# A change to a kernel

A Trainium2 kernel in raw Bass. Each change is traced through the code before it is run; then its result is given, and at the end why.

## The inputs

The reference program's inputs, by name, type and shape:

~~~text
x: float32 [3125, 128]
src: int32 [100000]
dst: int32 [100000]
edge_attr_64: float32 [100000, 64]
edge_weight: float32 [100000]
node_vec: float32 [3125]
L0_gnn_W_fc: float32 [8, 128, 16]
L0_gnn_a_l: float32 [8, 16]
L0_gnn_a_r: float32 [8, 16]
L0_gnn_ln_gamma: float32 [128]
L0_gnn_ln_beta: float32 [128]
L0_gnn_W1: float32 [128, 512]
L0_gnn_b1: float32 [512]
L0_gnn_W2: float32 [512, 128]
L0_gnn_b2: float32 [128]
L1_gnn_Wt: float32 [1, 64]
L1_gnn_bt: float32 [64]
L1_gnn_Wq1: float32 [128, 128]
L1_gnn_bq1: float32 [128]
L1_gnn_Wk1: float32 [128, 128]
L1_gnn_bk1: float32 [128]
L1_gnn_Wv1: float32 [128, 128]
L1_gnn_bv1: float32 [128]
L1_gnn_We1: float32 [128, 128]
L1_gnn_Wskip1: float32 [128, 128]
L1_gnn_bskip1: float32 [128]
L1_gnn_Wq2: float32 [128, 128]
L1_gnn_bq2: float32 [128]
L1_gnn_Wk2: float32 [128, 128]
L1_gnn_bk2: float32 [128]
L1_gnn_Wv2: float32 [128, 128]
L1_gnn_bv2: float32 [128]
L1_gnn_We2: float32 [128, 128]
L1_gnn_Wskip2: float32 [128, 128]
L1_gnn_bskip2: float32 [128]
L2_gnn_Wq: float32 [128, 128]
L2_gnn_bq: float32 [128]
L2_gnn_Wk: float32 [128, 128]
L2_gnn_bk: float32 [128]
L2_gnn_Wv: float32 [128, 128]
L2_gnn_bv: float32 [128]
L2_gnn_Wr: float32 [128, 128]
L2_gnn_br: float32 [128]
L3_gnn_Wl1: float32 [128, 128]
L3_gnn_Wr1: float32 [128, 128]
L3_gnn_att1: float32 [8, 16]
L3_gnn_b1: float32 [128]
L3_gnn_g1: float32 [128]
L3_gnn_be1: float32 [128]
L3_gnn_Wl2: float32 [128, 128]
L3_gnn_Wr2: float32 [128, 128]
L3_gnn_att2: float32 [8, 16]
L3_gnn_b2: float32 [128]
L3_gnn_g2: float32 [128]
L3_gnn_be2: float32 [128]
~~~

## The kernel

This version passes the check below. Parts that the changes do not touch are left out, as marked.

~~~python
from contextlib import ExitStack
import numpy as np
import concourse.bass as bass
from concourse import mybir
F32 = mybir.dt.float32
I32 = mybir.dt.int32
BF16 = mybir.dt.bfloat16
ALU = mybir.AluOpType
ACT = mybir.ActivationFunctionType
AX = mybir.AxisListType
P = 128
D = 128
G = 8
HALF = G // 2
SLOTS = 4
CHUNKS = 4
FIRST_CHUNK = 4
FAR = -1.0e38
TINY = 1.0e-9
EPS = 1.0e-5
MAGIC = 12582912.0
TWO_PI_HIGH = 6.28125
TWO_PI_LOW = float(2 * np.pi - 6.28125)
def bc(ap, shape):
    return ap.to_broadcast(shape)
class Plan:
    def __init__(self, nc, ctx, x, src, edge_attr):
# ... lines 28 to 31 left out
        self.TT = self.NG * G
        self.TB = -(-self.TT // P)
        self.NB = -(-self.N // P)
# ... lines 35 to 38 left out
        def sb(name, shape, dt=F32):
            return ctx.enter_context(nc.sbuf_tensor(name, shape, dt))
        def dram(name, shape):
            return nc.dram_tensor(name, shape, F32, kind="Internal").ap()
        NB, TB, NP, TT = self.NB, self.TB, self.NP, self.TT
        self.banks = [ctx.enter_context(nc.psum_tensor(f"bank{b}", [P, 512], F32)) for b in range(8)]
# ... lines 45 to 67 left out
        self.compact_i = sb("compact_i", [P, NB], I32)
        self.dl_tab = dram("dl_tab", [TB * P, self.DL_W])
        self.neg_tab = dram("neg_tab", [TB * P, 2 * P])
        self.row_tab = dram("row_tab", [2 * TB * P])
        self.gat_tab = dram("gat_tab", [NP, D + 16])
        self.kv_tab = dram("kv_tab", [NP, 2 * D])
        self.xl_tab = dram("xl_tab", [NP, D])
        self.q_tab = dram("q_tab", [NP + P, D])
        self.er_tab = dram("er_tab", [NP + P, 8])
        self.attr_tab = dram("attr_tab", [self.NG * P, G * P])
        self.part_tab = {H: dram(f"part_tab{H}", [TT * P, D + 2 * H]) for H in (8, 4)}
def wait(eng, sem, value):
    if isinstance(value, int) and value <= 0:
        return
    eng.wait_ge(sem, value)
def settle(eng, passed):
    eng.sem_inc(passed, 1)
class Stage:
    def __init__(self, nc, shared):
        self.nc, self.shared, self.used = nc, shared, {}
        shared["stages"] += 1
        self.number = shared["stages"]
        self.free = shared["sets"][self.number % 2]
        self.left = shared["left"]
    def __call__(self, name):
        if name not in self.used:
            if len(self.used) == len(self.free):
                self.free.append(self.nc.alloc_semaphore(f"stage_semaphore_{self.number % 2}_{len(self.free)}"))
            self.used[name] = self.free[len(self.used)]
        return self.used[name]
    def clear_last(self, pe):
        for s in self.left:
            pe.sem_clear(s)
    def indirect(self, name):
        return self.nc.alloc_semaphore(self.name(name))
    def lasting(self, name):
        known = self.shared["lasting"]
        if name not in known:
            known[name] = [self.nc.alloc_semaphore(name), 0]
        known[name][1] += 1
        return known[name][0], known[name][1] - 1
    def name(self, name):
        return f"s{self.number}_{name}"
    def tensor(self, ctx, name, shape, dt=F32):
        return ctx.enter_context(self.nc.sbuf_tensor(self.name(name), shape, dt))
    def close(self):
        self.shared["left"] = list(self.used.values())
def chain(eng, sem):
    count = [0]
    def link(ins):
        count[0] += 1
        ins.then_inc(sem, 1)
        eng.wait_ge(sem, count[0])
    return link
def setup_graph(nc, pl, sems, x, src, dst, edge_weight, node_vec):
    sem = Stage(nc, sems)
    TB, NB = pl.TB, pl.NB
    E = pl.E
# ... lines 126 to 129 left out
    with ExitStack() as ctx:
        def sb(name, shape, dt=F32):
            return sem.tensor(ctx, name, shape, dt)
# ... lines 133 to 146 left out
        lr_last = sb("lr_last", [P, TB])
# ... lines 148 to 154 left out
        tile_id = sb("tile_id", [P, TB])
        tile_last = sb("tile_last", [P, TB])
# ... lines 157 to 175 left out
        lr_end = sb("lr_end", [P, NB])
# ... lines 177 to 179 left out
        te = sb("te", [P, NB])
        tmp = sb("tmp", [P, NB])
        node_id = sb("node_id", [P, NB])
        before = sb("before", [P, NB])
# ... lines 184 to 189 left out
        tables, marks, rows = sem("tables_stored"), sem("marks_stored"), sem("rows_stored")
# ... lines 191 to 204 left out
        with nc.Block() as block:
            @block.sync
            def _(sp):
                def load_tiles(tile, flat):
                    n = 0
                    if whole_blocks:
# ... lines 211 to 232 left out
                sp.dma_start(pl.node_vec_sb[:, 0:full], node_vec[0:full * P].rearrange("(b p) -> p b", p=P),
                             allow_slow_non_contiguous=True).then_inc(small_loaded, 16)
                sp.dma_start(pl.node_vec_sb[0:pl.N - full * P, full:full + 1],
                             node_vec[full * P:pl.N].rearrange("(p b) -> p b", b=1),
                             allow_slow_non_contiguous=True).then_inc(small_loaded, 16)
                sp.wait_ge(zero_done, 1)
                sp.dma_start(pl.q_tab[pl.NP:pl.NP + P, :], zeros[:, :]).then_inc(zeroed, 16)
# ... lines 240 to 243 left out
                sp.wait_ge(rows_copied, 1)
                sp.dma_start(pl.row_tab.rearrange("(k p) -> k p", p=P), tile_rows_t[:, :]).then_inc(rows, 16)
                sp.wait_ge(rows, 16)
                n = TB * P
                sp.dma_start(pl.whole_row[:, :], pl.row_tab[0:n].partition_broadcast(P)).then_inc(row_loaded, 16)
# ... lines 249 to 282 left out
            def _(act):
                act.wait_ge(made, 16)
                act.activation(node_row, node_row_i, ACT.Copy).then_inc(node_row_ready, 1)
            @block.vector
            def _(v):
# ... lines 288 to 324 left out
                v.tensor_scalar(neg[:, :, P:2 * P], last_in_tile[:, :, :], FAR, None, ALU.mult)
                v.tensor_scalar(lr_last[:, :], rank1[:, :, P - 1], -1.0, None, ALU.add).then_inc(last_ready, 1)
                link(v.tensor_scalar(dl[:, :, P:2 * P], rank1[:, :, :], -1.0, None, ALU.add))
                v.wait_ge(shifted, 2)
# ... lines 329 to 336 left out
                link(v.tensor_tensor_scan(running[:, :], ones_row[:, 0:TB], totals[:, :], 0.0, ALU.mult, ALU.add))
                link(v.tensor_tensor(running[:, :], running[:, :], totals[:, :], ALU.subtract))
                link(v.tensor_tensor(window[:, :], running[:, :], ps[2][:, 0:TB], ALU.add))
                link(v.tensor_tensor(window[:, :], window[:, :], start[:, :, 0], ALU.add))
                v.tensor_scalar(tile_rows[:, TB:2 * TB], window[:, :], -1.0, None, ALU.add)
                link(v.tensor_scalar(whole[:, :], lr_last[:, :], 0.0, None, ALU.is_equal))
                link(v.tensor_scalar(prev_dst[:, :], start[:, :, 0], -1.0, 1.0, ALU.mult, ALU.add))
                v.tensor_scalar(pl.goes_on_pen[:, :], prev_dst[:, :], -FAR, FAR, ALU.mult, ALU.add)
                v.tensor_tensor(tile_rows[:, 0:TB], whole[:, :], prev_dst[:, :], ALU.mult).then_inc(rows_ready, 1)
                v.wait_ge(ended_summed, 1)
                v.tensor_copy(tb_i[:, :], ps[6][:, 256:256 + NB]).then_inc(tb_ready, 1)
                v.tensor_copy(tb_f[:, :], ps[6][:, 256:256 + NB])
                link(v.tensor_scalar(tile_id[:, :], node_id[:, 0:TB], float(P), None, ALU.mult))
                link(v.tensor_tensor(tile_last[:, :], tile_id[:, :], lr_last[:, :], ALU.add))
                link(v.tensor_scalar(tile_last[:, :], tile_last[:, :], float(pl.TT * P - 1), None, ALU.min))
                v.tensor_copy(pl.tile_last_i[:, :], tile_last[:, :])
                v.wait_ge(rows_turned, 1)
                v.tensor_copy(tile_rows_t[:, :], ps[3][0:2 * TB, 0:P]).then_inc(rows_copied, 1)
                for n, out in enumerate((pl.src_col, pl.rank_col, pl.last_col, pl.weight_col)):
                    for half in range(2):
                        v.wait_ge(turned, 2 * n + half + 1)
                        lo, hi = (0, 4) if half == 0 else (4, TB)
                        v.tensor_copy(out[:, lo * P:hi * P], ps[4 + half][:, 0:(hi - lo) * P]).then_inc(turned_used, 1)
                v.wait_ge(row_loaded, 32)
                v.tensor_copy(pl.window_i[:, :], window_f[:, :])
                v.tensor_scalar(pl.whole_pen[:, :], pl.whole_row[:, :], -FAR, FAR, ALU.mult, ALU.add)
                for half, (lo, hi) in enumerate(halves):
# ... lines 364 to 368 left out
                    link(v.tensor_tensor(hit[:, h, :], bc(pl.iota_free[:, :].unsqueeze(1), [P, n, P]),
                                         bc(pe_pos[:, h].unsqueeze(2), [P, n, P]), ALU.is_equal))
                    link(v.tensor_tensor(hit[:, h, :], hit[:, h, :], found[:, h, P:2 * P], ALU.mult))
                    link(v.tensor_reduce(lr_sel[:, h], hit[:, h, :], AX.X, ALU.add))
                v.scalar_tensor_tensor(row_end[:, :], tb_f[:, :], float(P), cnt[:, :], ALU.mult, ALU.add
                                       ).then_inc(end_ready, 1)
                v.wait_ge(end_shifted, 1)
                link(v.tensor_copy(row_start[:, :], ps[6][:, 0:NB]))
                link(v.tensor_tensor(row_start[:, 1:NB], row_start[:, 1:NB], ps[6][:, 64:64 + NB - 1], ALU.add))
                v.tensor_tensor(pl.has_edges[:, :], row_end[:, :], row_start[:, :], ALU.is_gt).then_inc(has_ready, 1)
                v.wait_ge(has_ready, 1)
                link(v.tensor_scalar(at_edge[:, :], cnt[:, :], 0.0, None, ALU.is_equal))
                link(v.tensor_tensor(te[:, :], tb_f[:, :], at_edge[:, :], ALU.subtract))
                link(v.tensor_scalar(te[:, :], te[:, :], 0.0, None, ALU.max))
                link(v.tensor_tensor(lr_end[:, :], at_edge[:, :], found[:, :, 2 * P], ALU.mult))
                link(v.tensor_tensor(lr_end[:, :], lr_end[:, :], lr_sel[:, :], ALU.add))
                link(v.scalar_tensor_tensor(tmp[:, :], te[:, :], float(P), lr_end[:, :], ALU.mult, ALU.add))
                v.tensor_copy(pl.part_i[:, :], tmp[:, :])
                v.wait_ge(has_prefix, 1)
                link(v.tensor_copy(n_tot[:, :], ps[7][:, 64:64 + NB]))
                link(v.tensor_tensor_scan(n_run[:, :], ones_row[:, 0:NB], n_tot[:, :], 0.0, ALU.mult, ALU.add))
                link(v.tensor_tensor(before[:, :], n_run[:, :], n_tot[:, :], ALU.subtract))
                link(v.tensor_tensor(before[:, :], before[:, :], ps[7][:, 0:NB], ALU.add))
                link(v.tensor_tensor(compact[:, :], node_id[:, :], before[:, :], ALU.subtract))
                link(v.tensor_tensor(compact[:, :], compact[:, :], bc(n_run[:, NB - 1:NB], [P, NB]), ALU.add))
                link(v.tensor_tensor(tmp[:, :], before[:, :], compact[:, :], ALU.subtract))
                link(v.tensor_tensor(tmp[:, :], tmp[:, :], pl.has_edges[:, :], ALU.mult))
                link(v.tensor_tensor(compact[:, :], compact[:, :], tmp[:, :], ALU.add))
                link(v.tensor_copy(pl.compact_i[:, :], compact[:, :]))
            @block.tensor
            def _(pe):
                sem.clear_last(pe)
                def shift(bank, vals, n, done):
                    pe.matmul(ps[bank][:, 0:n], shift_m[:, :], vals[:, 0:n], start=True, stop=True)
                    pe.matmul(ps[bank][:, 64:64 + n - 1], corner_m[:, :], vals[:, 0:n - 1], start=True, stop=True
                              ).then_inc(done, 1)
                def prefix(bank, vals, n, done):
                    pe.matmul(ps[bank][:, 0:n], below_m[:, :], vals[:, 0:n], start=True, stop=True)
                    pe.matmul(ps[bank][:, 64:64 + n], ones_m[:, :], vals[:, 0:n], start=True, stop=True
                              ).then_inc(done, 1)
                pe.wait_ge(made, 13)
                pe.wait_ge(last_ready, 1)
# ... lines 411 to 438 left out
def edge_sweep(nc, pl, sems, kind, H, tab, q_tab, part_tab, last_rows, scale, w):
    sem = Stage(nc, sems)
    TW = tab.shape[1]
    QW = q_tab.shape[1]
    C = D // H
    R = G * H
    W = D + 2 * H
    NG = pl.NG
    QB = 1 if kind == "gat" else 2
    PAIR = 2
    NPAIR = G // PAIR
    S = SLOTS
    act_builds = kind in ("tconv", "gatv2")
    with ExitStack() as ctx:
        def sb(name, shape, dt=F32):
            return sem.tensor(ctx, name, shape, dt)
        rows = [sb(f"rows{u}", [P, G, TW]) for u in range(S)]
# ... lines 456 to 467 left out
        part = [sb(f"part{u}", [P, G, W]) for u in range(S)]
# ... lines 469 to 493 left out
        part_stored = [sem(f"part_stored{u}") for u in range(S)]
# ... lines 495 to 512 left out
        STEPS = {"gat": 6, "gatv2": 4}.get(kind, 0)
# ... lines 514 to 526 left out
        FIRST, LAST = 2 * S, (NG - 3) // S * S
        def bodies(eng, body):
            for i, k, u in ring[:NG + 3]:
                body(i, k, u, i)
        def near(i, k, u, n, d):
            return i + d, k + (u + d) // S, (u + d) % S, n + d
        def tiles_of(n):
            return pl.last_tiles if n == NG - 1 else G
        def has(n, d=0):
            return 0 <= n + d < NG
        with nc.Block() as block:
            @block.sync
            def _(sp):
                window = [sp.alloc_register(sem.name(f"window{t}")) for t in range(G)]
                def load(i, k, u, n):
                    if n >= S:
                        wait(sp, q_done, (i - S + 1) * QB)
                    sp.load(window, pl.window_i[0:1, bass.ds(i * G, G)])
                    for t in range(G):
                        first = sp.snap(window[t], min_val=0, max_val=pl.NP)
                        sp.dma_start(qwin[u][:, t, :], q_tab[bass.ds(first, P), :]).then_inc(q_loaded[u], 16)
                    if n >= S:
                        wait(sp, max_done, i - S + 1)
                    marks = pl.neg_tab[bass.ds(i * G, G), :].unsqueeze(1)
                    sp.dma_start(neg[u][:, :], bc(marks, [G, H, 2 * P])).then_inc(neg_loaded[u], 16)
                    if kind == "tconv":
                        sp.dma_start(attr_t[u][:, :], pl.attr_tab[bass.ds(i * P, P), :]).then_inc(attr_loaded[u], 16)
                def load_messages(i, k, u, n):
                    if n >= S:
                        wait(sp, attr_turned, 2 * (i - S + 1))
                    if n < NG - 1:
                        src_ap = pl.edge_attr[bass.ds(i * (G * P), G * P), :].rearrange("(t p) c -> p t c", p=P)
                        sp.dma_start(attr[u][:, :, 64:D], src_ap).then_inc(attr_loaded[u], 16)
                        return
# ... lines 561 to 563 left out
                    if full:
                        sp.dma_start(attr[u][:, 0:full, 64:D],
                                     pl.edge_attr[base:base + full * P, :].rearrange("(t p) c -> p t c", p=P)
                                     ).then_inc(attr_loaded[u], 16)
                    if pl.E > base + full * P:
                        sp.dma_start(attr[u][0:pl.E - base - full * P, full, 64:D],
                                     pl.edge_attr[base + full * P:pl.E, :]).then_inc(attr_loaded[u], 16)
                def store_parts(i, k, u, n):
                    wait(sp, part_copied, (i + 1) * NPAIR)
                    out = part_tab[bass.ds(i * (G * P), G * P), :].rearrange("(t p) w -> p t w", p=P)
                    sp.dma_start(out, part[u][:, :, :]).then_inc(part_stored[u], 16)
                def store_attr(i, k, u, n):
                    wait(sp, attr_copied, 2 * (i + 1))
                    sp.dma_start(pl.attr_tab[bass.ds(i * P, P), :], attr_t[u % 2][:, :]).then_inc(attr_stored[u % 2], 16)
                def body(*g):
                    n = g[3]
                    if has(n, 2):
                        load(*near(*g, 2))
                    if kind == "gat" and has(n):
                        load_messages(*g)
                    if kind == "gat" and has(n, -3):
                        store_attr(*near(*g, -3))
                    if has(n, -2):
                        store_parts(*near(*g, -2))
                load(0, 0, 0, 0)
                load(1, 0, 1, 1)
                bodies(sp, body)
                for u in range(S):
                    count = len(range(u, NG, S))
                    sp.wait_ge(part_stored[u], 16 * count)
                if kind == "gat":
                    for u in range(2):
                        sp.wait_ge(attr_stored[u], 16 * len(range(u, NG, 2)))
            @block.gpsimd
            def _(pool):
                def gather(i, k, u, n):
                    if n >= S:
                        wait(pool, msg_done, 3 * (i - S + 1))
                    settle(pool, pool_passed)
                    for t in range(tiles_of(n)):
                        pool.indirect_dma_start(out=rows[u][:, t, :], out_offset=None, in_=tab,
                                                in_offset=bass.IndirectOffsetOnAxis(
                                                    ap=pl.src_col[:, i * G + t:i * G + t + 1], axis=0)
                                                ).then_inc(gathered[u], 16)
                def body(*g):
                    if has(g[3], 2):
                        gather(*near(*g, 2))
# ... lines 611 to 613 left out
                for u in range(S):
                    pool.wait_ge(part_stored[u], 16 * len(range(u, done_blocks * (P // G), S)))
                gather_last(pool, pl, part_tab, last_rows, last_got, 0, done_blocks)
            @block.scalar
            def _(act):
                def copy_hot(i, k, u, n):
                    wait(act, hot_turned, i + 1)
                    act.activation(hot_t[:, :, :], hot_ps[:, 0:G * P].rearrange("p (t e) -> p t e", t=G), ACT.Copy
                                   ).then_inc(hot_copied, 1)
                def cast_hot(i, k, u, n):
                    wait(act, hot_built, i + 1)
                    if n >= S:
                        wait(act, part_done, NPAIR * (i - S + 1))
                    act.activation(hot[u][:, :, :], hot_b[u % 2][:, :, :], ACT.Copy).then_inc(hot_cast, 1)
                def measure(i, k, u, n, half):
                    if n >= 1:
                        wait(act, hot_built, i)
                    for t in range(half * HALF, (half + 1) * HALF):
                        ins = act.activation(gap[:, t, :], pl.iota_free[:, :], ACT.Abs, scale=-1.0,
                                             bias=pl.rank_col[:, bass.ds(i * G + t, 1)])
                    if half:
                        ins.then_inc(gap_done, 1)
                def build_hot(i, k, u, n):
                    wait(act, gap_done, i + 1)
                    if n >= 2:
                        wait(act, hot_turned, i - 1)
                        wait(act, hot_cast, i - 1)
                    act.activation(hot_b[u % 2][:, :, :], gap[:, :, :], ACT.Relu, scale=-1.0, bias=pl.one[:, 0:1]
                                   ).then_inc(hot_built, 1)
                def exps(i, k, u, n):
                    wait(act, diff_done, i + 1)
                    if n >= 1:
                        wait(act, prob_turned, i)
                    act.activation(prob[:, :], diff[:, :], ACT.Exp, scale=scale).then_inc(exp_done, 1)
                def copy_parts(i, k, u, n, c):
                    if n >= S and c == 0:
                        wait(act, part_stored[u], 16 * k)
                    wait(act, part_done, NPAIR * i + c + 1)
                    act.activation(part[u][:, PAIR * c:PAIR * (c + 1), :],
                                   part_ps[c % 2][:, 0:PAIR * W].rearrange("p (t w) -> p t w", t=PAIR), ACT.Copy
                                   ).then_inc(part_copied, 1)
                def folds(i, k, u, n):
                    wait(act, angle_done, i + 1)
                    act.activation(ang2[u][:, :, :], ang2[u][:, :, :], ACT.Abs).then_inc(folded, 1)
                def cosines(i, k, u, n):
                    wait(act, folded, i + 1)
                    if n >= S:
                        wait(act, attr_turned, 2 * (i - S + 1))
                    act.activation(attr[u][:, :, 0:64], ang2[u][:, :, :], ACT.Sin, scale=-1.0, bias=pl.half_pi[:, 0:1]
                                   ).then_inc(cos_done, 1)
                def copy_attr(i, k, u, n, h):
                    if n >= 2 and h == 0:
                        wait(act, attr_stored[u % 2], 16 * (2 * k + u // 2))
                    wait(act, attr_turned, 2 * i + h + 1)
                    act.activation(attr_t[u % 2][:, h * HALF * P:(h + 1) * HALF * P], turn_ps[:, :], ACT.Copy
                                   ).then_inc(attr_copied, 1)
# ... lines 670 to 710 left out
                def turn_hot(i, k, u, n):
                    wait(pe, hot_built, i + 1)
                    if n >= 1:
                        wait(pe, hot_copied, i)
                    for t in range(G):
                        ins = pe.transpose(hot_ps[:, t * P:(t + 1) * P], hot_b[u % 2][:, t, :], pl.ident_b[:, :])
                    ins.then_inc(hot_turned, 1)
# ... lines 718 to 736 left out
                def turn_probs(i, k, u, n):
                    wait(pe, exp_done, i + 1)
                    settle(pe, pe_passed)
                    pe.transpose(max_ps, seg_max[:, :], pl.ident[0:R, 0:R])
                    pe.transpose(prob_ps, prob[:, :], pl.ident[0:R, 0:R]).then_inc(prob_turned, 1)
                def turn_alpha(i, k, u, n):
                    wait(pe, alpha_done, QB * (i + 1))
                    if n >= 1:
                        wait(pe, msg_done, 3 * i)
                    settle(pe, pe_passed)
                    pe.transpose(alpha_t, alpha[:, :, :].rearrange("p t h -> p (t h)"), pl.ident[:, :]
                                 ).then_inc(alpha_turned, 1)
                def sum_parts(i, k, u, n, c):
                    if c == 0:
                        wait(pe, hot_cast, i + 1)
                        wait(pe, msg_done, 3 * (i + 1))
                    if n >= 1 or c >= 2:
                        wait(pe, part_copied, NPAIR * i + c - 1)
                    for t in range(PAIR):
                        ins = pe.matmul(part_ps[c % 2][:, t * W:(t + 1) * W], hot[u][:, PAIR * c + t, :],
                                        msg[u % 2][:, PAIR * c + t, :], start=True, stop=True)
                    ins.then_inc(part_done, 1)
                def turn_attr(i, k, u, n, h):
                    wait(pe, cos_done, i + 1)
                    if n < NG - 1:
                        wait(pe, attr_loaded[u], 16 * (k + 1))
                    else:
                        rest = pl.E - (NG - 1) * G * P
                        wait(pe, attr_loaded[u], 16 * (k + (rest >= P) + (rest % P > 0)))
                    if n >= 1 or h:
                        wait(pe, attr_copied, 2 * i + h)
                    for t in range(HALF):
                        ins = pe.transpose(turn_ps[:, t * P:(t + 1) * P], attr[u][:, h * HALF + t, :], pl.ident[:, :])
                    ins.then_inc(attr_turned, 1)
# ... lines 771 to 797 left out
            def _(v):
                def build_hot(i, k, u, n):
                    if n >= 2:
                        wait(v, hot_turned, i - 1)
                        wait(v, hot_cast, i - 1)
                    v.tensor_tensor(hot_b[u % 2][:, :, :], bc(iota_ps.unsqueeze(1), [P, G, P]),
                                    bc(pl.rank_col[:, bass.ds(i * G, G)].unsqueeze(2), [P, G, P]),
                                    ALU.is_equal).then_inc(hot_built, 1)
                def maxima(i, k, u, n):
                    wait(v, alpha_turned, i + 1)
# ... lines 808 to 815 left out
                    if n >= 1:
                        wait(v, exp_done, i)
                    v.tensor_tensor(diff[:, :], alpha_t, seg_max[:, :], ALU.subtract).then_inc(diff_done, 1)
                def stepper(i, done=0):
                    at = [done]
                    def then(ins):
                        at[0] += 1
                        ins.then_inc(step, 1)
                        wait(v, step, i * STEPS + at[0])
                    return then
                def scores_gat(i, k, u, n):
                    if n >= 1:
                        wait(v, alpha_turned, i)
                    wait(v, q_done, i + 1)
                    s = prod[0][:, 0, 0:G * H].rearrange("p (t h) -> p t h", h=H)
                    v.tensor_tensor(s, q_ps[0][:, 0:G * H].rearrange("p (t h) -> p t h", h=H),
                                    rows[u][:, :, D:D + H], ALU.add).then_inc(q_used, 1)
                    wait(v, q_used, i + 1)
                    v.scalar_tensor_tensor(alpha[:, :, :], s, 0.01, s, ALU.mult, ALU.max).then_inc(alpha_done, 1)
                def scores(i, k, u, n, h):
# ... lines 836 to 848 left out
                    if kind == "gatv2":
                        v.tensor_tensor(prod[h][:, :, :], q, rows[u][:, t0:t1, :], ALU.add).then_inc(q_used, 1)
                        wait(v, q_used, 2 * i + h + 1)
                        flat = prod[h][:, :, :].rearrange("p t d -> p (t d)")
# ... lines 853 to 855 left out
                    else:
                        v.tensor_tensor(prod[h][:, :, :], q, rows[u][:, t0:t1, 0:D], ALU.mult).then_inc(q_used, 1)
                        wait(v, q_used, 2 * i + h + 1)
                    v.tensor_reduce(alpha[:, t0:t1, :], prod[h][:, :, :].rearrange("p t (h c) -> p t h c", c=C),
# ... lines 860 to 928 left out
    return last_got, passes, done_blocks
def gather_last(pool, pl, part_tab, last_rows, got, first, end):
    for g in range(first, end):
        pool.indirect_dma_start(out=last_rows[:, g, :], out_offset=None, in_=part_tab[0:min(end * P, pl.TT) * P, :],
                                in_offset=bass.IndirectOffsetOnAxis(ap=pl.tile_last_i[:, g:g + 1], axis=0)
                                ).then_inc(got, 16)
def node_stage(nc, pl, sems, merge=None, after=None, vectors=(), norm_input=False, proj=None, pieces=(), out=None,
               ffn=None):
    sem = Stage(nc, sems)
    TB, NB = pl.TB, pl.NB
    NT = TB * P
# ... lines 940 to 943 left out
    HALVES = ((0, 4), (4, TB))
    if merge:
        H, scale, last_rows, (last_got, merges, done_blocks) = merge
        W = D + 2 * H
        C = D // H
        head = pl.head8 if H == 8 else pl.head4
        part_tab = pl.part_tab[H]
    if proj:
# ... lines 952 to 954 left out
        TW = D + 16 if gat else D * n_cols
        table = pl.gat_tab if gat else (pl.kv_tab if n_cols == 2 else pl.xl_tab)
        q_tab = pl.er_tab if gat else pl.q_tab
    with ExitStack() as ctx:
        def sb(name, shape, dt=F32):
            return sem.tensor(ctx, name, shape, dt)
        if merge:
# ... lines 962 to 964 left out
            keep_e, take_e = sb("keep_e", [H, NT]), sb("take_e", [H, NT])
            first = sb("first", [P, TB, W])
            carry = sb("carry", [P, TB, D])
            m_run, m_all = sb("m_run", [P, TB, H]), sb("m_all", [P, TB, H])
            d_own, d_run = sb("d_own", [P, TB, H]), sb("d_run", [P, TB, H])
            f_own, f_run = sb("f_own", [P, TB, H]), sb("f_run", [P, TB, H])
            s_own, s_run = sb("s_own", [P, TB, H]), sb("s_run", [P, TB, H])
            own = sb("own", [P, NB, W])
            share, weight = sb("share", [P, NB, H]), sb("weight", [P, NB, H])
            att = pl.hn if after == "ffn" else own[:, :, 0:D]
            first_rows = part_tab.rearrange("(t r) w -> t (r w)", r=P)
            full_tiles = pl.TT // P * P
            own_got = [sem.lasting(f"own_gathered{c}")[0] for c in range(len(chunks))]
            turned_tiles, copied = sem("turned_tiles"), sem("copied")
            args_ready, exps_ready, spread = sem("args_ready"), sem("exps_ready"), sem("spread")
            carried, back = sem("carried"), sem("back")
            firsts_zeroed, firsts_loaded, firsts_joined = sem("firsts_zeroed"), sem("firsts_loaded"), sem("firsts_joined")
            firsts_stored, join_args, join_exps = sem("firsts_stored"), sem("join_args"), sem("join_exps")
            first_dmas = (full_tiles > 0) + (pl.TT > full_tiles)
        stats, moments = sb("stats", [P, NB, 6]), sb("moments", [P, NB, 2])
        std, rstd, shift = sb("std", [P, NB]), sb("rstd", [P, NB]), sb("shift", [P, NB])
        if after == "ffn":
            W1, b1, W2 = ffn
            PARTS = W1.shape[1] // P
# ... lines 989 to 1000 left out
        rows = [sb(f"row{n}", [P, D]) for n in range(len(vectors))]
# ... lines 1002 to 1035 left out
        def rows_ready(eng, c):
            if gat:
                eng.wait_ge(terms_ready, c + 1)
            else:
                eng.wait_ge(written, chunks[c][1] * len(groups))
        with nc.Block() as block:
            @block.sync
            def _(sp):
# ... lines 1044 to 1058 left out
                if after == "norm":
                    for t, a in ((gamma_col, vectors[1]), (beta_col, vectors[2])):
                        sp.dma_start(t[:, :], a.rearrange("(p a) -> p a", a=1), allow_slow_non_contiguous=True
                                     ).then_inc(cols_loaded, 16)
                if after == "ffn":
                    sp.dma_start(w1[:, :], W1).then_inc(ffn_loaded, 16)
                    sp.dma_start(w2[:, :, :], W2.rearrange("(c p) n -> p c n", p=P)).then_inc(ffn_loaded, 16)
                    sp.dma_start(b1_col[:, :], b1.rearrange("(c p) -> p c", p=P), allow_slow_non_contiguous=True
                                 ).then_inc(ffn_loaded, 16)
                for t, a in pieces:
                    sp.dma_start(t[:, :], a if len(a.shape) == 2 else a.partition_broadcast(P)).then_inc(pieces_loaded, 16)
                if merge:
                    def move_firsts(cols, done, load):
                        def move(tile, rows):
                            dst, src = (tile, rows) if load else (rows, tile)
                            sp.dma_start(dst, src).then_inc(done, 16)
                        n = full_tiles // P
                        if n:
                            move(first[:, 0:n, 0:cols], first_rows[0:full_tiles, 0:cols].rearrange("(g p) w -> p g w", p=P))
                        if pl.TT > full_tiles:
                            move(first[0:pl.TT - full_tiles, n, 0:cols], first_rows[full_tiles:pl.TT, 0:cols])
                    sp.wait_ge(firsts_zeroed, 1)
                    move_firsts(W, firsts_loaded, True)
                    sp.wait_ge(firsts_joined, 1)
                    move_firsts(D + H, firsts_stored, False)
                    sp.wait_ge(firsts_stored, 16 * first_dmas)
                n_stored = 0
                for c, (lo, hi) in enumerate(chunks):
                    if proj:
                        rows_ready(sp, c)
                        sp.dma_start(table[lo * P:hi * P, :].rearrange("(b p) w -> p b w", p=P), t_rows[:, lo:hi, :]
                                     ).then_inc(stored, 16)
                    if out is not None:
                        sp.wait_ge(stream_ready, c + 1)
# ... lines 1093 to 1107 left out
            def _(pool):
                if merge:
                    gather_last(pool, pl, part_tab, last_rows, last_got, done_blocks, TB)
                    pool.wait_ge(firsts_stored, 16 * first_dmas)
                    for c, (lo, hi) in enumerate(chunks):
                        for b in range(lo, hi):
# ... lines 1114 to 1128 left out
            def _(pe):
                sem.clear_last(pe)
                if after == "norm":
                    pe.wait_ge(loaded, 16 * n_loads)
                    pe.wait_ge(beta_ready, 1)
                    pe.matmul(ps[7][:, 0:n_out * D], beta_wide[:, :], wcat[:, :], start=True, stop=True).then_inc(beta_done, 1)
                if merge:
                    pe.wait_ge(last_got, 16 * TB * (merges + 1))
# ... lines 1137 to 1144 left out
                    for f, bank in ((keep_e, 0), (take_e, 2)):
                        for half, (a, b) in enumerate(HALVES):
                            pe.matmul(ps[bank + half][:, 0:(b - a) * P], head[0:H, :], f[:, a * P:b * P], start=True,
                                      stop=True).then_inc(spread, 1)
                    pe.wait_ge(carried, 2)
                    for half, (a, b) in enumerate(HALVES):
# ... lines 1151 to 1159 left out
                if proj:
# ... lines 1161 to 1163 left out
                    def turn(b):
                        pe.wait_ge(block_ready, b + 1)
                        wait(pe, turned_copied, b - 1)
                        pe.transpose(in_ps[b % 2][:, 0:P], x_in[:, b, :], pl.ident[:, :]).then_inc(turned, 1)
                    def multiply(c):
                        lo, hi = chunks[c]
                        turn(lo)
                        for b in range(lo, hi):
                            if b + 1 < hi:
                                turn(b + 1)
                            pe.wait_ge(turned_copied, b + 1)
                            wait(pe, written, (b - len(out_ps) + 1) * len(groups))
                            pe.matmul(out_ps[b % len(out_ps)][:, 0:n_out * D], ht[b % 2][:, :], wcat[:, :], start=True,
                                      stop=True).then_inc(multiplied, 1)
                def ffn_turn(b):
                    wait(pe, ffn_copied, b - 1)
                    pe.transpose(ps[b % 2][:, 0:P], pl.hn[:, b, :], pl.ident[:, :]).then_inc(ffn_turned, 1)
                def ffn_hidden(b):
                    pe.wait_ge(ffn_copied, b + 1)
                    wait(pe, hidden_used, b - 1)
                    for k in range(PARTS):
                        ins = pe.matmul(hidden_ps[b % 2][:, k * P:(k + 1) * P], w1[:, k * P:(k + 1) * P], ffn_t[b % 2][:, :],
                                        start=True, stop=True)
                    ins.then_inc(hidden_done, 1)
                def ffn_out(b):
                    pe.wait_ge(hidden_used, b + 1)
                    wait(pe, ffn_added, b - 1)
                    for k in range(PARTS):
                        ins = pe.matmul(ffn_ps[b % 2][:, 0:D], hidden[b % 2][:, k, :], w2[:, k, :], start=(k == 0),
                                        stop=(k == PARTS - 1))
                    ins.then_inc(ffn_done, 1)
# ... lines 1195 to 1231 left out
                def roots(c):
                    lo, hi = chunks[c]
                    norms[0] += 1
                    act.wait_ge(moments_ready, norms[0])
                    act.activation(std[:, lo:hi], moments[:, lo:hi, 1], ACT.Sqrt, bias=pl.eps[:, 0:1]).then_inc(std_ready, 1)
                def elus(c):
                    lo, hi = chunks[c]
                    act.wait_ge(elu_args, c + 1)
                    act.activation(below[:, 0:hi - lo, :], below[:, 0:hi - lo, :], ACT.Exp).then_inc(elu_exps, 1)
                def ffn_copy(b):
                    act.wait_ge(ffn_turned, b + 1)
                    wait(act, hidden_done, b - 1)
                    act.activation(ffn_t[b % 2][:, :], ps[b % 2][:, 0:P], ACT.Copy).then_inc(ffn_copied, 1)
                def ffn_relu(b):
                    act.wait_ge(hidden_done, b + 1)
                    wait(act, ffn_done, b - 1)
                    for k in range(PARTS):
                        ins = act.activation(hidden[b % 2][:, k, :], hidden_ps[b % 2][:, k * P:(k + 1) * P], ACT.Relu,
                                             bias=b1_col[:, k:k + 1])
                    ins.then_inc(hidden_used, 1)
                def feed_forward(c):
                    if c == 0:
                        act.wait_ge(ffn_loaded, 48)
                    lo, hi = chunks[c]
                    ffn_copy(lo)
                    for b in range(lo, hi):
                        if b + 1 < hi:
                            ffn_copy(b + 1)
                        ffn_relu(b)
                def inputs(c):
                    act.wait_ge(input_ready, c + 1)
                    def put(b):
                        if norm_input:
                            act.activation(x_in[:, b, :], pl.x_sb[:, b, :], ACT.Relu, scale=rstd[:, b:b + 1],
                                           bias=shift[:, b:b + 1]).then_inc(block_ready, 1)
                        elif after == "norm":
                            act.activation(x_in[:, b, :], att[:, b, :], ACT.Identity, scale=rstd[:, b:b + 1],
                                           bias=shift[:, b:b + 1]).then_inc(block_ready, 1)
                        else:
                            act.sem_inc(block_ready, 1)
# ... lines 1272 to 1298 left out
            def _(v):
                link = chain(v, dve)
                def tiles():
                    v.memset(first[:, :, :], 0.0).then_inc(firsts_zeroed, 1)
                    for t in (num_run, den_run, top_run):
                        ins = v.memset(t[:, 0:1], 0.0)
# ... lines 1305 to 1307 left out
                    link(v.tensor_tensor(keep[:, :], top_run[:, 0:NT], pl.whole_pen[0:H, :], ALU.add))
                    link(v.tensor_tensor(keep[:, :], keep[:, :], top_run[:, 1:1 + NT], ALU.subtract))
                    v.tensor_tensor(take[:, :], top[:, :], top_run[:, 1:1 + NT], ALU.subtract).then_inc(args_ready, 1)
                    v.wait_ge(exps_ready, 2)
                    link(v.tensor_tensor(den[:, :], den[:, :], take_e[:, :], ALU.mult))
                    v.tensor_tensor_scan(den_run[:, 1:1 + NT], keep_e[:, :], den[:, :], 0.0, ALU.mult, ALU.add).then_inc(carried, 1)
                    v.wait_ge(spread, 4)
                    for half, (a, b) in enumerate(HALVES):
                        link(v.tensor_tensor(num[:, a * P:b * P], num[:, a * P:b * P], ps[2 + half][:, 0:(b - a) * P], ALU.mult))
                    a = HALVES[0][1] * P
                    link(v.tensor_tensor_scan(num_run[:, 1:1 + a], ps[0][:, 0:a], num[:, 0:a], 0.0, ALU.mult, ALU.add))
                    v.tensor_tensor_scan(num_run[:, 1 + a:1 + NT], ps[1][:, 0:NT - a], num[:, a:NT], num_run[:, a:a + 1],
                                         ALU.mult, ALU.add).then_inc(carried, 1)
                    v.wait_ge(back, 3)
                    v.wait_ge(firsts_loaded, 16 * first_dmas)
                    into = ps[6][:, 0:2 * TB * H].rearrange("p (g k h) -> p g k h", k=2, h=H)
                    link(v.tensor_tensor(m_run[:, :, :], into[:, :, 1, :], bc(pl.goes_on_pen[:, :].unsqueeze(2), [P, TB, H]), ALU.add))
                    link(v.tensor_tensor(m_all[:, :, :], first[:, :, D + H:W], m_run[:, :, :], ALU.max))
                    v.tensor_tensor(d_own[:, :, :], first[:, :, D + H:W], m_all[:, :, :], ALU.subtract)
                    v.tensor_tensor(d_run[:, :, :], m_run[:, :, :], m_all[:, :, :], ALU.subtract).then_inc(join_args, 1)
                    v.wait_ge(join_exps, 2)
                    v.tensor_tensor(s_own[:, :, :], first[:, :, D:D + H], f_own[:, :, :], ALU.mult)
                    v.tensor_tensor(s_run[:, :, :], into[:, :, 0, :], f_run[:, :, :], ALU.mult)
                    x = first[:, :, 0:D].rearrange("p g (h c) -> p g h c", c=C)
                    v.tensor_tensor(x, x, bc(f_own[:, :, :].unsqueeze(3), [P, TB, H, C]), ALU.mult)
                    for half, (a, b) in enumerate(HALVES):
# ... lines 1334 to 1336 left out
                    link(v.tensor_tensor(first[:, :, D:D + H], s_own[:, :, :], s_run[:, :, :], ALU.add))
                    v.tensor_tensor(first[:, :, 0:D], first[:, :, 0:D], carry[:, :, :], ALU.add).then_inc(firsts_joined, 1)
                def join(c):
                    lo, hi = chunks[c]
                    n, s = hi - lo, slice(lo, hi)
                    v.wait_ge(own_got[c], 16 * n * (merges + 1))
                    link(v.tensor_scalar(share[:, s, :], own[:, s, D:D + H], TINY, None, ALU.max))
                    link(v.reciprocal(weight[:, s, :], share[:, s, :]))
                    link(v.tensor_tensor(weight[:, s, :], weight[:, s, :], bc(pl.has_edges[:, s].unsqueeze(2), [P, n, H]), ALU.mult))
                    link(v.tensor_tensor(att[:, s, :].rearrange("p b (h c) -> p b h c", c=C),
                                         own[:, s, 0:D].rearrange("p b (h c) -> p b h c", c=C),
                                         bc(weight[:, s, :].unsqueeze(3), [P, n, H, C]), ALU.mult))
# ... lines 1349 to 1399 left out
                def feed_forward(c):
                    lo, hi = chunks[c]
                    link(v.tensor_tensor(pl.x_sb[:, lo:hi, :], pl.x_sb[:, lo:hi, :], h[:, lo:hi, :], ALU.add))
                    for b in range(lo, hi):
                        v.wait_ge(ffn_done, b + 1)
                        v.tensor_tensor(pl.x_sb[:, b, :], pl.x_sb[:, b, :], ffn_ps[b % 2][:, 0:D], ALU.add).then_inc(ffn_added, 1)
                    v.wait_ge(ffn_added, hi)
                def products(c):
# ... lines 1408 to 1418 left out
                    if gat:
                        lo, hi = chunks[c]
                        n, s = hi - lo, slice(lo, hi)
                        K = gat[0].shape[1]
# ... lines 1423 to 1454 left out
                else:
                    for c in range(len(chunks)):
# ... lines 1457 to 1460 left out
                        if norm_input:
                            if ins is not None:
                                link(ins)
                            ins = mean_and_spread(c, pl.x_sb)
                        ins.then_inc(input_ready if proj else stream_ready, 1)
                        if proj and c >= 1 and not normed:
                            products(c - 1)
# ... lines 1468 to 1470 left out
def gnn_kernel(nc, a, out):
    sems = {"sets": ([], []), "left": [], "lasting": {}, "stages": 0}
    with ExitStack() as ctx:
        pl = Plan(nc, ctx, a["x"], a["src"], a["edge_attr_64"])
        def tile(c, name, shape):
            return c.enter_context(nc.sbuf_tensor(name, shape, F32))
        last_flat = tile(ctx, "last_rows", [P, pl.TB * (D + 16)])
        last_rows = {H: last_flat[:, 0:pl.TB * (D + 2 * H)].rearrange("p (g w) -> p g w", w=D + 2 * H) for H in (8, 4)}
        def sweep(kind, H, tab, q_tab, scale, w):
            return H, scale, last_rows[H], edge_sweep(nc, pl, sems, kind, H, tab, q_tab, pl.part_tab[H], last_rows[H], scale, w)
# ... lines 1481 to 1487 left out
        def conv(n):
            w = {k: a[f"L1_gnn_{k}{n}"] for k in ("Wq", "bq", "Wk", "bk", "Wv", "bv", "Wskip", "bskip")}
            return [w["Wq"], w["Wk"], w["Wv"], w["Wskip"]], [w["bq"], w["bk"], w["bv"], w["bskip"]], ["q", "k", "v", "res"], None
# ... lines 1491 to 1502 left out
        node_stage(nc, pl, sems, merge=parts, after="stream", norm_input=True,
                   proj=([w["Wq"], w["Wk"], w["Wv"], w["Wr"]], [w["bq"], w["bk"], w["bv"], w["br"]],
                         ["q", "k", "v", "res"], None))
        parts = sweep("mha", 4, pl.kv_tab, pl.q_tab, 32 ** -0.5, {})
        def post(n):
            return [a["L3_gnn_b" + n], a["L3_gnn_g" + n], a["L3_gnn_be" + n]]
# ... lines 1509 to 1518 left out
        node_stage(nc, pl, sems, merge=parts, after="norm_stream", vectors=post("2"), out=out)
def kernel(**inputs):
# ... lines 1521 to 1526 left out
    for name, value in inputs.items():
        a = _np.ascontiguousarray(value)
        arrays["in_" + name] = a
        args[name] = nc.dram_tensor("in_" + name, a.shape, _mybir.dt.from_np(a.dtype), kind="ExternalInput").ap()
    out = nc.dram_tensor("out", arrays["in_x"].shape, F32, kind="ExternalOutput").ap()
# ... lines 1532 to 1534 left out
~~~

## The check

Each version is built for the chip and then run in the instruction-level simulator with its race detector on. The run must end, and the outputs must be finite and agree with the reference within bounds. A version can fail by a data race, a semaphore race, a deadlock, NaN or inf, wrong values, a read of memory that it has not written, or a refusal by the build. The simulator fills memory that was never written with NaN and refuses most reads of bytes that still belong to an earlier tile.

## Change 1, to the kernel above

~~~diff
--- before.py
+++ after.py
@@ -75,7 +75,7 @@
         self.q_tab = dram("q_tab", [NP + P, D])
         self.er_tab = dram("er_tab", [NP + P, 8])
         self.attr_tab = dram("attr_tab", [self.NG * P, G * P])
-        self.part_tab = {H: dram(f"part_tab{H}", [TT * P, D + 2 * H]) for H in (8, 4)}
+        self.part_tab = {H: dram(f"part_tab{H}", [TT * P + TT, D + 2 * H]) for H in (8, 4)}
 def wait(eng, sem, value):
     if isinstance(value, int) and value <= 0:
         return
@@ -346,8 +346,13 @@
                 v.wait_ge(ended_summed, 1)
                 v.tensor_copy(tb_i[:, :], ps[6][:, 256:256 + NB]).then_inc(tb_ready, 1)
                 v.tensor_copy(tb_f[:, :], ps[6][:, 256:256 + NB])
-                link(v.tensor_scalar(tile_id[:, :], node_id[:, 0:TB], float(P), None, ALU.mult))
-                link(v.tensor_tensor(tile_last[:, :], tile_id[:, :], lr_last[:, :], ALU.add))
+                def part_row(row, tile, rank, w):
+                    link(v.tensor_scalar(row, tile, 1.0 / G, 0.5 / G - 0.5, ALU.mult, ALU.add))
+                    link(v.tensor_scalar(row, row, MAGIC, None, ALU.add))
+                    link(v.tensor_scalar(row, row, MAGIC, None, ALU.subtract))
+                    link(v.scalar_tensor_tensor(row, row, float(G * P - G), tile, ALU.mult, ALU.add))
+                    return v.scalar_tensor_tensor(row, rank, float(G), row, ALU.mult, ALU.add)
+                link(part_row(tile_last[:, :], node_id[:, 0:TB], lr_last[:, :], TB))
                 link(v.tensor_scalar(tile_last[:, :], tile_last[:, :], float(pl.TT * P - 1), None, ALU.min))
                 v.tensor_copy(pl.tile_last_i[:, :], tile_last[:, :])
                 v.wait_ge(rows_turned, 1)
@@ -382,7 +387,12 @@
                 link(v.tensor_scalar(te[:, :], te[:, :], 0.0, None, ALU.max))
                 link(v.tensor_tensor(lr_end[:, :], at_edge[:, :], found[:, :, 2 * P], ALU.mult))
                 link(v.tensor_tensor(lr_end[:, :], lr_end[:, :], lr_sel[:, :], ALU.add))
-                link(v.scalar_tensor_tensor(tmp[:, :], te[:, :], float(P), lr_end[:, :], ALU.mult, ALU.add))
+                link(part_row(tmp[:, :], te[:, :], lr_end[:, :], NB))
+                link(v.tensor_scalar(te[:, :], te[:, :], float(pl.TT * P), None, ALU.add))
+                link(v.tensor_tensor(te[:, :], te[:, :], tmp[:, :], ALU.subtract))
+                link(v.tensor_scalar(lr_end[:, :], lr_end[:, :], 0.0, None, ALU.is_equal))
+                link(v.tensor_tensor(te[:, :], te[:, :], lr_end[:, :], ALU.mult))
+                link(v.tensor_tensor(tmp[:, :], tmp[:, :], te[:, :], ALU.add))
                 v.tensor_copy(pl.part_i[:, :], tmp[:, :])
                 v.wait_ge(has_prefix, 1)
                 link(v.tensor_copy(n_tot[:, :], ps[7][:, 64:64 + NB]))
@@ -570,8 +580,8 @@
                                      pl.edge_attr[base + full * P:pl.E, :]).then_inc(attr_loaded[u], 16)
                 def store_parts(i, k, u, n):
                     wait(sp, part_copied, (i + 1) * NPAIR)
-                    out = part_tab[bass.ds(i * (G * P), G * P), :].rearrange("(t p) w -> p t w", p=P)
-                    sp.dma_start(out, part[u][:, :, :]).then_inc(part_stored[u], 16)
+                    out = part_tab[bass.ds(i * (G * P), G * P), :].rearrange("(p t) w -> p (t w)", t=G)
+                    sp.dma_start(out, part[u][:, :, :].rearrange("p t w -> p (t w)")).then_inc(part_stored[u], 16)
                 def store_attr(i, k, u, n):
                     wait(sp, attr_copied, 2 * (i + 1))
                     sp.dma_start(pl.attr_tab[bass.ds(i * P, P), :], attr_t[u % 2][:, :]).then_inc(attr_stored[u % 2], 16)
@@ -972,8 +982,10 @@
             own = sb("own", [P, NB, W])
             share, weight = sb("share", [P, NB, H]), sb("weight", [P, NB, H])
             att = pl.hn if after == "ffn" else own[:, :, 0:D]
-            first_rows = part_tab.rearrange("(t r) w -> t (r w)", r=P)
             full_tiles = pl.TT // P * P
+            full_blocks, rest_groups = full_tiles // P, (pl.TT - full_tiles) // G
+            rank0 = part_tab[0:pl.TT * P, :].rearrange("(n r t) w -> n r t w", r=P, t=G)[:, 0, :, :]
+            joined_rows = part_tab[pl.TT * P:pl.TT * P + pl.TT, :]
             own_got = [sem.lasting(f"own_gathered{c}")[0] for c in range(len(chunks))]
             turned_tiles, copied = sem("turned_tiles"), sem("copied")
             args_ready, exps_ready, spread = sem("args_ready"), sem("exps_ready"), sem("spread")
@@ -1068,19 +1080,19 @@
                 for t, a in pieces:
                     sp.dma_start(t[:, :], a if len(a.shape) == 2 else a.partition_broadcast(P)).then_inc(pieces_loaded, 16)
                 if merge:
-                    def move_firsts(cols, done, load):
-                        def move(tile, rows):
-                            dst, src = (tile, rows) if load else (rows, tile)
-                            sp.dma_start(dst, src).then_inc(done, 16)
-                        n = full_tiles // P
-                        if n:
-                            move(first[:, 0:n, 0:cols], first_rows[0:full_tiles, 0:cols].rearrange("(g p) w -> p g w", p=P))
-                        if pl.TT > full_tiles:
-                            move(first[0:pl.TT - full_tiles, n, 0:cols], first_rows[full_tiles:pl.TT, 0:cols])
                     sp.wait_ge(firsts_zeroed, 1)
-                    move_firsts(W, firsts_loaded, True)
+                    for t in range(G):
+                        rows_t = rank0[0:full_tiles // G, t, :].rearrange("(g n) w -> n g w", n=P // G)
+                        sp.dma_start(first[t:P:G, 0:full_blocks, :], rows_t).then_inc(firsts_loaded, 16)
+                    for n in range(rest_groups):
+                        sp.dma_start(first[n * G:(n + 1) * G, full_blocks, :], rank0[full_tiles // G + n, :, :]
+                                     ).then_inc(firsts_loaded, 16)
                     sp.wait_ge(firsts_joined, 1)
-                    move_firsts(D + H, firsts_stored, False)
+                    sp.dma_start(joined_rows[0:full_tiles, :].rearrange("(g p) w -> p g w", p=P),
+                                 first[:, 0:full_blocks, :]).then_inc(firsts_stored, 16)
+                    if pl.TT > full_tiles:
+                        sp.dma_start(joined_rows[full_tiles:pl.TT, :], first[0:pl.TT - full_tiles, full_blocks, :]
+                                     ).then_inc(firsts_stored, 16)
                     sp.wait_ge(firsts_stored, 16 * first_dmas)
                 n_stored = 0
                 for c, (lo, hi) in enumerate(chunks):
@@ -1319,7 +1331,7 @@
                     v.tensor_tensor_scan(num_run[:, 1 + a:1 + NT], ps[1][:, 0:NT - a], num[:, a:NT], num_run[:, a:a + 1],
                                          ALU.mult, ALU.add).then_inc(carried, 1)
                     v.wait_ge(back, 3)
-                    v.wait_ge(firsts_loaded, 16 * first_dmas)
+                    v.wait_ge(firsts_loaded, 16 * (G + rest_groups))
                     into = ps[6][:, 0:2 * TB * H].rearrange("p (g k h) -> p g k h", k=2, h=H)
                     link(v.tensor_tensor(m_run[:, :, :], into[:, :, 1, :], bc(pl.goes_on_pen[:, :].unsqueeze(2), [P, TB, H]), ALU.add))
                     link(v.tensor_tensor(m_all[:, :, :], first[:, :, D + H:W], m_run[:, :, :], ALU.max))
~~~

### Trace

1. The hunks in diff order.
 - `part_tab` grows from TT*P to TT*P + TT rows (DRAM).
 - Setup: `part_row` replaces the `tile_id` arithmetic and fills `tile_last` from `node_id[:, 0:TB]` and `lr_last`.
 - Setup: `tmp` comes from `part_row(te, lr_end)`, then five linked ops redirect some entries.
 - `store_parts` writes "(p t) w -> p (t w)".
 - node_stage: `first_rows` goes; `full_blocks`, `rest_groups`, `rank0`, `joined_rows` arrive.
 - sync: `move_firsts` becomes G loads into `first[t:P:G, ...]`, `rest_groups` loads, and one or two stores to `joined_rows`.
 - vector: the `firsts_loaded` wait becomes 16 * (G + rest_groups).

2. New table layout. The store covers rows i*1024 to i*1024+1023, and "(p t)" with t=8 puts `part[u][p, t, :]` at row 1024*i + 8*p + t. Both sides are [128, 8*W]; for H=8, W=144 and each partition sends 1152 contiguous floats. In `part[u]`, t and w are adjacent, so the grouping is contiguous; in DRAM, 8 consecutive rows are contiguous too. The lead dimension is 128 partitions. The increment stays 16 on `part_stored[u]`, so the counts in `copy_parts` (16*k), at the end of sync, and in gpsimd hold. The 1024 rows touched are the same set as before, so groups remain disjoint.

3. Does `part_row` produce 1024*q + 8*rank + r for tile 8q+r? First op: tile/8 + 0.0625 - 0.5 = q + r/8 - 0.4375. At r=0 that is q-0.4375, at r=7 q+0.4375. Adding MAGIC = 12582912, in a range where fp32 spacing is 1, rounds to q in both cases, and the subtraction is a separate linked instruction that returns exact q. Then q*(1024-8) + 8q + r = 1024q + r. Last, rank*8 is added. Tile 0 rank 0 gives 0; tile 13 rank 5 gives q=1, 1024+5+40=1069, and the store gives 1024+8*5+5=1069. Tile 1023 rank 127 gives 130048+7+1016=131071. `HALVES` with one 512-column bank per half bounds TB by 8, so all numbers stay under 2^24.

4. Are the in-place operations ordered? The Trainium skill warns that the drain does not make a same-engine read-after-write safe. Each of the first four ops is wrapped in `link`, which increments and waits; the fifth is returned and the callers wrap it in `link(part_row(...))`. `lr_last` was already consumed under earlier links, and `node_id` is read where the removed line read it. Operands are elementwise-identical patterns of [P, TB] or [P, NB] fp32 in SBUF. The argument `w` is unused, which is harmless.

5. Clamp and bounds for `tile_last`. Absent tiles have q >= NG, since TT = NG*G, so even rank -1 yields at least TT*P - 8, and `min` caps at TT*P - 1. `gather_last` with source `part_tab[0:min(end * P, pl.TT) * P, :]` needs tiles of blocks before `end` to land there: 128 is a multiple of 8, so a block is 16 whole groups and its rows fill the same 16384-row span. The partial gather after `done_blocks * (P // G)` groups reads only completed groups.

6. The end-of-node index. After `part_row`, `te` becomes te + TT*P, then minus `tmp`, times (lr_end == 0), and is added to `tmp`. For rank 0 the result is TT*P + te; otherwise `tmp` is unchanged. Every op is linked. Does anything later need the old `te` or `lr_end`? The following printed lines use `tmp`, `before`, `compact` and `n_run` among others, but neither `te` nor `lr_end`. A node without edges before the first edge has te=0; with lr_end 0 it reads row TT*P, which is stored. The source expression of the `own` gather lies in left-out lines (1114 to 1128); whether it spans the enlarged table is not shown.

7. Loads of first rows. `rank0` has shape [NG, 8, W], element (n, t) at row 1024*n + t, which is rank 0 of tile 8n+t. For t=3, `rank0[0:full_tiles//8, 3, :]` as "(g n) w -> n g w" with n=16 gives (n, g) = group 16g+n. Destination `first[3:128:8]` has 16 partitions 3, 11, ..., 123. Group 16g+n, t=3 is tile 128g + 8n + 3, whose partition is 8n+3: match. At t=7 the partitions are 7 to 127, also 16. The rest loads put group full_tiles/8+n on partitions 8n..8n+7 of column `full_blocks`: match.

8. Is a partition step of 8 legal? The skill's one-row rule is for compute engines; for DMAs it says the partition comes from dim 0 and forbids later dims from stepping partitions. Here the step is in dim 0, and later dims stay inside `first`'s row. The sources have contiguous last dimensions. The eight loads write disjoint partitions, so their lack of mutual order does no harm.

9. Counts. Loads: 8 + rest_groups DMAs, each +16; the vector wait is exactly 16 * (G + rest_groups), the total, so no partial mix satisfies it. `HALVES` uses (4, TB), so a working case has full_tiles > 0 and no empty slice; the stores then number 1 + (TT > full_tiles) = `first_dmas`, matching the waits on sync and gpsimd.

10. Data ordering around the move. `firsts_zeroed` is awaited before any load, so the memset precedes it. The previous sweep's sync waits for all `part_stored` counts, so rank-0 rows have landed; all NG groups are stored, so all are written. The stores now carry W columns: the last H were loaded and only read by vector, after which `firsts_joined` fires. Absent tiles in `first` are not stored. `joined_rows[128g+p]` receives `first[p, g]`, the row TT*P + tile of step 6.

11. Could joined stores collide with other traffic? They lie at rows TT*P and up, outside every `store_parts` range and outside the `gather_last` source. gpsimd waits `firsts_stored` before the own gathers. The raw rank-0 rows are no longer overwritten, and the only printed consumer of joined values is the redirected index; a tile whose last rank is 0 still takes its raw row in `gather_last`, as when that gather preceded joining. A later stage rewriting `joined_rows` comes after vector has awaited `own_got[c]`.

12. Weighing. No fault was found. The riskiest new access is the strided `first[t:P:G, 0:full_blocks, :]` load; `v.wait_ge(firsts_loaded, 16 * (G + rest_groups))` closes its completion and the index arithmetic its placement. The remaining doubt is the unseen own gather. The forecast is that the version passes.

Verdict before the run: it passes the check (chance of passing: 86 in 100).

### Result

The version passed the check. It also gave the right result on a Trainium2 chip.

## Why change 1 passed

A near version produced NaN or inf:

~~~text
NonfiniteError: part_tab8 has 256 nan elements, 1.3888888888888888% of the runs that the gather moves
~~~

From that version to this one:

~~~diff
--- before.py
+++ after.py
@@ -1089,8 +1089,8 @@
                                      ).then_inc(firsts_loaded, 16)
                     sp.wait_ge(firsts_joined, 1)
-                    sp.dma_start(joined_rows[0:full_tiles, 0:D + H].rearrange("(g p) w -> p g w", p=P),
-                                 first[:, 0:full_blocks, 0:D + H]).then_inc(firsts_stored, 16)
+                    sp.dma_start(joined_rows[0:full_tiles, :].rearrange("(g p) w -> p g w", p=P),
+                                 first[:, 0:full_blocks, :]).then_inc(firsts_stored, 16)
                     if pl.TT > full_tiles:
-                        sp.dma_start(joined_rows[full_tiles:pl.TT, 0:D + H], first[0:pl.TT - full_tiles, full_blocks, 0:D + H]
+                        sp.dma_start(joined_rows[full_tiles:pl.TT, :], first[0:pl.TT - full_tiles, full_blocks, :]
                                      ).then_inc(firsts_stored, 16)
                     sp.wait_ge(firsts_stored, 16 * first_dmas)
~~~

The place most easily broken is the new region behind `part_tab[pl.TT * P:pl.TT * P + pl.TT, :]`. Nothing but the two stores on sync writes those TT rows. Before the change, `move_firsts(D + H, firsts_stored, False)` could skip the last H columns, because it wrote over rank-0 rows that `store_parts` had already filled to all W columns. The new rows have no such earlier writer.

The redirected `tmp` index sends each node whose `lr_end` is 0 to row TT*P + te, and `own` is W wide. This version stores `first[:, 0:full_blocks, :]` and the remainder with all W columns. Their last H columns hold the maxima loaded from `rank0`, so the whole row is defined.

The near version stored only `0:D + H`. Its message reports 256 NaN elements as 1.3888888888888888% of the moved runs: 256 / 0.013888... = 18432 = 128 * 144, one gather of 128 full rows for H=8. With 8 unwritten columns per row, 256 is 32 such rows.

The deciding rule comes from the message and the check: every element of a gathered run must have been written, since unwritten memory holds NaN. The printed part of `join` uses only columns `0:D + H`; whether the tail would have altered an output was not run.

The trace in hindsight. The forecast was right. Step 10 decided it, noting "The stores now carry W columns", with steps 6 and 11 on the redirected row and the `firsts_stored` wait. It did not ask who else could fill the last H columns of the new rows, nor what a narrower store would leave there. Step 6 rested in part on the left-out own gather; the pass settles in the simulator that its source reaches the added rows, and the chip run gave the right result.

To carry over. When a partial-width store moves from rows that another store had already filled to newly allocated rows, check that every column a later gather moves is written there, even columns whose values the consumer ignores.
